# A change to a kernel

A Trainium2 kernel in raw Bass. Each change is traced through the code before it is run; then its result is given, and at the end why.

## The inputs

From the reference program:

~~~python
kernel_name = 'mk_flamingo_gated_d1_seqx_r4_ab3ac4'
~~~

The reference program's inputs, by name, type and shape:

~~~text
x: float32 [4, 512, 512]
ctx_2048: float32 [4, 512, 512]
g_xattn: float32 [1]
g_ffn: float32 [1]
L0_ffn_Wg: float32 [512, 8]
L0_ffn_w1: float32 [8, 512, 2048]
L0_ffn_w2: float32 [8, 2048, 512]
~~~

## The kernel

This version passes the check below. Parts that the changes do not touch are left out, as marked.

~~~python
from contextlib import ExitStack
import concourse.bass as bass
from concourse import mybir
F32 = mybir.dt.float32
F16 = mybir.dt.float16
BF16 = mybir.dt.bfloat16
I32 = mybir.dt.int32
ALU = mybir.AluOpType
ACT = mybir.ActivationFunctionType
X = mybir.AxisListType.X
P = 128
B, T, D = 4, 512, 512
E, F = 8, 2048
S = B * T
C = 640
MT = T // P
NT = S // P
KD = D // P
NF = F // P
NS = C // P
WIDE = 512
FULL = WIDE // P
REST = C - WIDE
PART = 32
PARTS = REST // PART
ORDER = [0, 1, FULL, 2, 3]
EPS = 1e-5
FP8_MAX = 448.0
ACT_EPS, W_EPS = 1e-4, 1e-6
EXPONENT = 0x7F800000
HALF_BIAS = 0x1FC00000
SNAP = 2.0 ** 20 * (1.0 + 2.0 ** -6)
SNAP_MIN = 1.5 * 2.0 ** 14 * (1.0 + 2.0 ** -6)
JC = KD * MT
GROUPS = ((0, 8), (8, 12), (12, 16))
NORMS = ((0, 4), (4, 8), (8, 12), (12, 15), (15, 16))
# ... lines 37 to 43 stand in the diff
def need(eng, sem, value):
    if not isinstance(value, int) or value > 0:
        eng.wait_ge(sem, value)
def alone(eng, sem):
    eng.sem_inc(sem, 1)
class Chain:
    def __init__(self, eng, sem, base, steps):
        self.eng, self.sem, self.base, self.steps, self.n = eng, sem, base, steps, 0
    def step(self, ins):
        ins.then_inc(self.sem, 1)
        self.n += 1
        self.eng.wait_ge(self.sem, self.base + self.n)
    def end(self):
        assert self.n == self.steps, (self.n, self.steps)
def build(nc, x, ctx_in, g_xattn, g_ffn, wg, w1, w2, out, xsplit, lists):
    with ExitStack() as stack:
        def sb(name, shape, dt):
            return stack.enter_context(nc.sbuf_tensor(name, shape, dt))
        def ps(name, shape, dt):
            return stack.enter_context(nc.psum_tensor(name, shape, dt))
        def sem(name):
            return stack.enter_context(nc.semaphore(name))
        x_t = x.rearrange("b (m p) d -> p (b m) d", p=P)
        ctx_t = ctx_in.rearrange("b (k p) n -> b p k n", p=P)
        out_t = out.rearrange("b (m p) d -> b p m d", p=P)
        out_rows = out.rearrange("b t d -> (b t) d")
        xsplit_t = xsplit.rearrange("(b m p) c -> b p m c", p=P, m=MT)
        w1_t = w1.rearrange("e (k p) f -> e p k f", p=P)
        w2_t = w2.rearrange("e (f p) d -> e p f d", p=P)
        lists_t = lists.rearrange("(e s p) c -> e p s c", p=P, s=NS)
        lists_flat = lists.rearrange("(p r) c -> p (r c)", p=P)
        wg_t = wg.rearrange("(k p) e -> p k e", p=P)
        w1_stage = sb("w1_stage", [P, KD, F], F32)
        w2_stage = sb("w2_stage", [P, NF, D], F32)
        w1_split = sb("w1_split", [P, 2, KD, F], F16)
        KB = 256
        region = sb("region", [P, 102 * KB], F32)
        def cut(start_kib, kib, dt=F32):
            piece = region[:, start_kib * KB:(start_kib + kib) * KB]
            return piece if dt == F32 else piece.bitcast(dt)
        w2_split = cut(0, 32, F16).rearrange("p (h f d) -> p h f d", h=2, f=NF)
        hidden = cut(32, 32, F16).rearrange("p (h f c) -> p h f c", h=2, f=NF)
        hidden_rest = cut(64, 8, F16).rearrange("p (h f r c) -> p h f r c", h=2, r=PARTS, f=NF)
        rest_rows = cut(64, 8, F16).rearrange("p (h n) -> p h n", h=2)[:, :, 0:NF * PART]
        xT = cut(72, 10, F16).rearrange("p (j c) -> p j c", j=2 * KD)
        x_slots = cut(82, 10, F16).rearrange("p (s c) -> p s c", s=NS)
        acc = cut(92, 10).rearrange("p (s d) -> p s d", s=NS)
        x_all = cut(0, 32).rearrange("p (i d) -> p i d", i=NT)
        xq = [cut(40, 8), cut(32, 8)]
        ctx_late = [cut(48, 8), cut(56, 8)]
        xqT_odd = cut(64, 8)
        xn = cut(72, 8).rearrange("p (m d) -> p m d", m=MT)
        xn_split = cut(80, 8, F16).rearrange("p (m h d) -> p m h d", m=MT, h=2)
        xnT = cut(88, 8).rearrange("p (m k t) -> p m k t", m=MT, k=KD)
        logits, prob, chosen, pos = (
# ... lines 99 to 105 stand in the diff
            small[:, 3 * P + j * B * JC:3 * P + (j + 1) * B * JC].rearrange("p (b j) -> p b j", b=B) for j in range(4))
        c_all, x_top, x_safe = (small[:, 5 * P + j * JC:5 * P + (j + 1) * JC] for j in range(3))
        c_top = small[:, 6 * P:6 * P + JC]
        warm = small[:, 7 * P:7 * P + 2]
        rooms = w1_split[:, :, :, :].rearrange("p h k f -> p (h k f)").bitcast(F32)
        def room(start_kib, kib, dt=F32):
            piece = rooms[:, start_kib * KB:(start_kib + kib) * KB]
            return piece if dt == F32 else piece.bitcast(dt)
        xqT = [room(0, 8), xqT_odd]
        x_mag = room(8, 4, BF16)
        unread = room(28, 4, BF16)
        c_mag = [room(12, 4, BF16), room(16, 4, BF16)]
        w2_rooms = w2_stage[:, :, :].rearrange("p f d -> p (f d)")
        ctx = [w2_rooms[:, 0:8 * KB], w2_rooms[:, 8 * KB:16 * KB]] + ctx_late
# ... lines 120 to 125 stand in the diff
        gains = sb("gains", [P, 2], F32)
        tanhs = sb("tanhs", [P, 2], F32)
        bn = sb("bn", [P, MT, 6], F32)
        mv = sb("mv", [P, MT, 2], F32)
        neg_mean = sb("neg_mean", [P, 2, MT], F32)
        var_eps = sb("var_eps", [P, 2, MT], F32)
        std = sb("std", [P, 2, MT], F32)
        std2 = sb("std2", [P, MT], F32)
        rstd = sb("rstd", [P, MT], F32)
        bn2 = sb("bn2", [P, 2, MT, 6], F32)
        mv2 = sb("mv2", [P, NT, 2], F32)
        shift = sb("shift", [P, NT], F32)
        var_eps2 = sb("var_eps2", [P, NT], F32)
        std_b = sb("std_b", [P, NT], F32)
        std2_b = sb("std2_b", [P, NT], F32)
        rstd_b = sb("rstd_b", [P, NT], F32)
        squares = sb("squares", [P, 2, KD], F32)
        norms = sb("norms", [P, 2], F32)
        chosen16 = sb("chosen16", [P, NT, E], F16)
        loads = sb("loads", [P, E], I32)
        row_a = sb("row_a", [P, NT], F32)
        codes = sb("codes", [P, NT, E], F32)
        first_code = sb("first_code", [P, E], F32)
        marks = sb("marks", [P, NT, 3], F16)
        notes = sb("notes", [P, 2, NT, 2], F32)
        goals = sb("goals", [P, 2, NT], I32)
        code_of = sb("code_of", [P, 2, NT], F32)
# ... lines 153 to 176 left out
        mm1 = [ps(f"mm1_{i}", [P, 2, 512], F32) for i in range(2)]
        mm2 = [ps(f"mm2_{i}", [P, D], F32) for i in range(2)]
        marks_ps = ps("marks_ps", [P, 512], F32)
        xT_ps = ps("xT_ps", [P, 2 * KD, P], F16)
        def products(f):
            return mm1[0][:, f % 2, :]
        rest1 = mm1[1][:, 0, :].rearrange("p (f c) -> p f c", f=NF)
        rest1_flat = mm1[1][:, 0, :]
        rest_turns = xT_ps[:, :, :].rearrange("p (h j) t -> p h j t", h=2)
        rest2 = mm1[1][:, 1, :]
        rest_idle = mm1[0][:, 0, 0:E]
        turn_xs = [mm1[0][:, i, :].rearrange("p (k t) -> p k t", k=KD) for i in range(2)]
        turn_ns = [mm1[1][:, i, :].rearrange("p (k t) -> p k t", k=KD) for i in range(2)]
        prod = [mm2[0][:, :], mm2[1][:, :]]
        rest_columns = cut(64, 8, F16).rearrange("p (h n) -> p h n", h=2)
        w2_rows = cut(0, 32, F16).rearrange("p (h n) -> p h n", h=2)
        def rest_piece(h, c):
            if c == 0:
                return rest_rows[:, h, :].rearrange("p (f c) -> p f c", f=NF)
            return hidden_rest[:, h, :, c, :]
        def group_of(i):
            return [i0 <= i < i1 for i0, i1 in GROUPS].index(True)
        def norm_of(i):
            return [i0 <= i < i1 for i0, i1 in NORMS].index(True)
        def logits_of(g):
            return late_logit_ps if g == 2 else logit_ps
        def xqT_of(b):
            return xqT[b % 2].rearrange("p (m k t) -> p m k t", m=MT, k=KD)
        xT_banks = [xT_ps, mm2[0][:, :].bitcast(F16).rearrange("p (j t) -> p j t", j=2 * KD)]
        spare_ps = xT_ps[:, :, :].rearrange("p j t -> p (j t)").bitcast(F32)
        logit_ps = spare_ps[:, 0:NT * E].rearrange("p (i e) -> p i e", i=NT)
# ... lines 208 to 214 stand in the diff
                return cut(32, 8, F16)[:, i * C:(i + 1) * C]
            return cut(48, 16, F16)[:, (i - FIRST_KEPT) * C:(i - FIRST_KEPT + 1) * C]
        found_ps = marks_ps[:, 0:NS * 3].rearrange("p (s c) -> p s c", s=NS)
        names = """consts_in w1_in0 w1_in1 w1_in2 w1_in3 w2_in0 w2_in1
        w2_in2 w2_in3 rows_out split_out const_base consts tanh_ready prep
        var1 std1_ready centred x_up_ready x_mag_ready x_rounded xT_turned xqT_ready
        ctop ctop_turned ctop_diag ctop_all c_kept c_up_ready c_mag_ready c_rounded
        squared summed sums_read prod_done prod_read rows_new var2 std2_ready norm_scale xn_ready xn_hi
        xnT_turned xnT_ready logits_done logits_read exp_in exp_out chosen_ready rows_found gates_found placed place_read loads_ready first_list listed
        notes_ready zeros_in lists_out entries_in pool_passed dve_passed pe_passed onehot_ready found_done found_read idx_ready
        peak1_in peak1_out peak2_in peak2_out scale1_ready scale2_ready scaling
        peaked now_ready w1_hi w1_lo w2_hi w2_lo mm1_done hidden_hi hidden_done mm2_done combined
        turned_slots sp_passed rest_first rest_turned rest_kept rest_more rest_hi rest_lo rest2_done rest2_read rest_sum""".split()
        q = {n: sem(n) for n in names}
        x_in = [sem(f"x_in{b}") for b in range(B)]
        ctx_in_sem = [sem(f"ctx_in{b}") for b in range(B)]
        w1_in = [q[f"w1_in{k}"] for k in range(KD)]
        w2_in = [q[f"w2_in{k}"] for k in range(KD)]
        x_upped = [sem(f"x_upped{b}") for b in range(B)]
        xq_ready = [sem(f"xq_ready{b}") for b in range(B)]
        c_upped = [sem(f"c_upped{b}") for b in range(B)]
        c_ready = [sem(f"c_ready{b}") for b in range(B)]
        split_ready = [sem(f"split_ready{b}") for b in range(B)]
        x_got = [sem(f"x_got{s}") for s in range(NS)]
        acc_got = [sem(f"acc_got{s}") for s in range(NS)]
        xT_in = [sem(f"xT_in{s}") for s in range(NS)]
        rows_back = [sem(f"rows_back{s}") for s in range(NS)]
# ... lines 242 to 245 left out
        def _(sp):
            for b in range(B):
# ... lines 248 to 271 left out
            for b in range(B):
# ... lines 273 to 294 left out
        def _(pool):
# ... lines 296 to 298 left out
            for t, v in ((ident32, 0.0), (ident16, 0.0), (before, 0.0), (ones16, 1.0), (ones32, 1.0), (lower_e, 0.0),
# ... lines 300 to 304 left out
            for t in (ident32, ident16):
# ... lines 306 to 311 left out
            nc.gpsimd.iota(slot_iota[:, :], [[1, C]], base=1, channel_multiplier=0,
# ... lines 313 to 381 left out
            pool.wait_ge(q["split_out"], 32 * B)
# ... lines 383 to 385 left out
            pool.wait_ge(q["rows_out"], 16 * B)
# ... lines 387 to 411 left out
        def _(pe):
# ... lines 413 to 418 left out
            def spread_tops(b):
                pe.wait_ge(q["ctop_diag"], b + 1)
                pe.matmul(spread_ps, ones32[0:JC, :], c_most_diag, start=True, stop=True).then_inc(q["ctop_all"], 1)
# ... lines 422 to 430 left out
            def attend(b, ms=range(MT)):
                for m in ms:
# ... lines 433 to 435 left out
                    need(pe, q["prod_read"], i - len(prod) + 1)
                    for k in range(KD):
                        mm = pe.matmul(prod[i % len(prod)], xqT_of(b)[:, m, k, :], ctx[b][:, k * T:(k + 1) * T],
                                       start=(k == 0), stop=(k == KD - 1))
                    mm.then_inc(q["prod_done"], 1)
            def turn_norm(b, ms=range(MT)):
                for m in ms:
                    i = b * MT + m
                    pe.wait_ge(q["xn_ready"], i + 1)
                    if i == 0:
                        pe.wait_ge(q["sums_read"], 1)
                    need(pe, q["xnT_ready"], i - 1)
                    for k in range(KD):
                        mm = pe.transpose(turn_ns[m % 2][:, k, :], xn[:, m, k * P:(k + 1) * P], ident32[:, :])
                    mm.then_inc(q["xnT_turned"], 1)
            def router(b, ms=range(MT)):
                for m in ms:
                    i = b * MT + m
                    g = group_of(i)
                    if g == 2:
                        pe.wait_ge(q["xqT_ready"], NT)
                    else:
                        pe.wait_ge(q["c_kept"], B)
                        need(pe, q["logits_read"], min(g, 2))
                    pe.wait_ge(q["xnT_ready"], i + 1)
                    if i == 0:
                        pe.wait_ge(q["consts_in"], 48)
                    for k in range(KD):
                        mm = pe.matmul(logits_of(g)[:, i, :], xnT[:, m, k, :], wg_sb[:, k, :],
                                       start=(k == 0), stop=(k == KD - 1))
# ... lines 466 to 472 stand in the diff
                    pe.wait_ge(q["xqT_ready"], NT)
                else:
                    pe.wait_ge(q["place_read"], g)
                for j in range(*GROUPS[g]):
                    pe.matmul(place_ps[:, j, :], before[:, :], chosen16[:, j, :], start=(j == 0), stop=False,
                              skip_group_check=True)
                    mm = pe.matmul(place_ps[:, j + 1:NT + 1, :], ones16[:, :],
                                   chosen16[:, j:j + 1, :].broadcast_to([P, NT - j, E]), start=False,
                                   stop=(j == NT - 1), skip_group_check=True)
# ... lines 482 to 489 stand in the diff
                                       start=(i == 0 and s == 0), stop=(i == NT - 1), skip_group_check=True)
                    mm.then_inc(q["found_done"], 1)
            def find_gates():
                pe.wait_ge(q["first_list"], 1)
                pe.wait_ge(q["rows_found"], 1)
                for i in range(NT):
                    for s in range(NS):
                        mm = pe.matmul(found_ps[:, s, 1:3], first_onehot(i)[:, s * P:(s + 1) * P], marks[:, i, 1:3],
                                       start=False, stop=(i == NT - 1), skip_group_check=True)
                mm.then_inc(q["gates_found"], 1)
            def turn_slots(s, into):
                pe.wait_ge(x_got[s], 16)
                if s >= 2:
                    pe.wait_ge(xT_in[s - 2], 16)
# ... lines 504 to 514 stand in the diff
            spread_tops(1)
            turn_tops(2)
            spread_tops(2)
            turn_x(0, [0])
            turn_x(0, [1])
            turn_x(0, [2])
            turn_x(0, [3])
            attend(0, [0])
            turn_x(1, [0])
            attend(0, [1])
            attend(0, [2])
            attend(0, [3])
            attend(1, [0])
            turn_x(1, [1])
            sums(0)
            turn_tops(3)
            turn_x(1, [2])
            turn_x(1, [3])
            attend(1, [1])
            turn_x(2, [0])
            attend(1, [2])
            turn_x(2, [1])
            spread_tops(3)
            turn_norm(0, [0])
            turn_norm(0, [1])
            attend(1, [3])
            turn_norm(0, [2])
            turn_norm(0, [3])
            router(0, [0])
            turn_x(2, [2])
            attend(2, [0])
            router(0, [1])
            turn_x(2, [3])
            attend(2, [1])
            router(0, [2])
            attend(2, [2])
            turn_norm(1, [0])
            turn_norm(1, [1])
            attend(2, [3])
            router(0, [3])
            router(1, [0])
            router(1, [1])
            turn_x(3, [0])
            turn_x(3, [1])
            turn_norm(1, [2])
            turn_norm(1, [3])
            attend(3, [0])
# ... lines 562 to 568 stand in the diff
            router(1, [3])
            turn_norm(2, [1])
            attend(3, [3])
            router(2, [0])
            turn_norm(2, [2])
            turn_norm(2, [3])
            router(2, [1])
            router(2, [2])
            router(2, [3])
            turn_norm(3, [0])
            turn_norm(3, [1])
            turn_norm(3, [2])
            turn_norm(3, [3])
            place(0)
            router(3, [0])
            router(3, [1])
            place(1)
            router(3, [2])
            router(3, [3])
            find_rows(0, 6)
            find_rows(6, 8)
            find_rows(8, 12)
            place(2)
            find_rows(12, 16)
# ... lines 593 to 598 stand in the diff
            def first_rest(c):
                with nc.tensor.Fori(0, NF) as f:
                    for k in range(KD):
                        for wh, xh in PASSES:
                            pe.matmul(rest1_flat[:, bass.ds(f * PART, PART)], w1_split[:, wh, k, bass.ds(f * P, P)],
                                      xT[:, xh * KD + k, bass.ds(c * PART + WIDE, PART)],
                                      start=(k == 0 and wh + xh == 0), stop=(k == KD - 1 and wh == 1))
            def second_rest(f, first):
                for hh, wh in PASSES:
                    pe.matmul(rest2, rest_columns[:, hh, bass.ds(f * P, P)], w2_rows[:, wh, bass.ds(f * D, D)],
                              start=(first and hh + wh == 0), stop=(hh == 1), skip_group_check=True)
            def first_rows():
                wide = F // PARTS
                for k in range(KD):
                    for wh, xh in PASSES:
                        for g in range(PARTS):
                            mm = pe.matmul(rest1_flat[PART * g:PART * (g + 1), :], xT[:, xh * KD + k, WIDE:WIDE + PART],
                                           w1_split[:, wh, k, wide * g:wide * (g + 1)],
                                           start=(k == 0 and wh + xh == 0), stop=(k == KD - 1 and wh == 1))
                return mm
            def turn_rows():
                for hh in range(2):
                    for j in range(NF // PARTS):
                        mm = pe.transpose(rest_turns[:, hh, j, :], rest_rows[:, hh, P * j:P * (j + 1)], ident16[:, :])
                return mm
            def second(e, s, last, first=0, end=NF, extra=None):
                if first == 0:
                    pe.wait_ge(q["combined"], e * NS + (1 if s < 2 else ORDER.index(s - 2) + 2))
                for f in range(first, end):
# ... lines 628 to 630 left out
                    for hh, wh in PASSES:
                        mm = pe.matmul(mm2[s % 2][:, :], hidden[:, hh, f, s * P:(s + 1) * P], w2_split[:, wh, f, :],
# ... lines 633 to 635 left out
            def bump(name):
                pe.matmul(rest2[:, 0:E], ident16[:, :], ones16[:, 0:E], start=True, stop=True).then_inc(q[name], 1)
            def end_loop(name):
                pe.matmul(rest_idle, ident16[:, :], ones16[:, 0:E], start=True, stop=True).then_inc(q[name], 1)
# ... lines 640 to 680 left out
            def expert(e, last):
                for s in range(FULL):
                    pe.wait_ge(xT_in[s], 16 * e + 16)
                for f in range(NF):
                    pe.wait_ge(q["hidden_done"], e * NF + f + 1)
                    for k in range(KD):
                        for wh, xh in PASSES:
# ... lines 688 to 691 left out
                            mm = pe.matmul(products(f), w1_split[:, wh, k, f * P:(f + 1) * P], xT[:, xh * KD + k, 0:WIDE],
# ... lines 693 to 698 left out
                with pe.If(load <= WIDE):
                    no_rest(e, last)
                with pe.Else():
                    some_rest(e, last)
                    with pe.If(load <= WIDE + PART):
# ... lines 704 to 713 left out
        def _(act):
            def x_tile(b, m):
                return x_all[:, b * MT + m, :]
            def split_w1(n, k):
                act.wait_ge(q["scale1_ready"], n + 1)
                if isinstance(n, int):
                    if k < 2:
                        act.wait_ge(q["prod_done"], 3 * MT)
                    else:
                        act.wait_ge(q["x_rounded"], 2 * B)
                        act.wait_ge(q["c_rounded"], B)
# ... lines 725 to 771 left out
            def square(j, k):
                act.wait_ge((w1_in, w2_in)[j][k], 16)
                need(act, q["squared"], j * KD + k)
                data = (w1_stage[:, k, :], w2_stage[:, WF * k:WF * (k + 1), :].rearrange("p f d -> p (f d)"))[j]
                nc.scalar.activation(unread, data, ACT.Square, accum_out=squares[:, j, k:k + 1]).then_inc(q["squared"], 1)
# ... lines 777 to 792 left out
            def copy_norm(b, ms):
                for m in ms:
                    need(act, q["logits_done"], (b - 1) * MT + m + 1)
                    act.wait_ge(q["xnT_turned"], b * MT + m + 1)
                    nc.scalar.activation(xnT[:, m, :, :], turn_ns[m % 2], ACT.Copy).then_inc(q["xnT_ready"], 1)
# ... lines 798 to 832 left out
            square(0, 0)
# ... lines 834 to 840 left out
            square(0, 1)
            row_mag(2, 0)
            square(0, 2)
            square(0, 3)
# ... lines 845 to 855 left out
            centre(3)
            copy_turned(2, [0])
            normalise(0, [0])
            normalise(0, [1])
            copy_norm(0, [0])
            copy_turned(2, [1])
            normalise(0, [2])
            normalise(0, [3])
            copy_norm(0, [1])
            up(3, 0)
            down(2, [2])
            down(2, [3])
            halve(0, 0)
            row_mag(3, 0)
            copy_turned(2, [2])
            root(1)
            up(3, 1)
            halve(0, 1)
            copy_norm(0, [2])
            row_mag(3, 1)
            context_mag(3)
            copy_norm(0, [3])
            down(3, [0])
            normalise(1, [0])
            normalise(1, [1])
            copy_turned(2, [3])
            down(3, [1])
# ... lines 883 to 900 stand in the diff
            root(2)
            copy_turned(3, [3])
            normalise(2, [0])
            normalise(2, [1])
            normalise(2, [2])
            normalise(2, [3])
            halve(2, 0)
            root(3)
            halve(2, 1)
            keep_logits(0)
            copy_norm(2, [0])
            copy_norm(2, [1])
            split_w1(0, 1)
            copy_norm(2, [2])
            root(4)
            copy_norm(2, [3])
            normalise(3, [0])
            normalise(3, [1])
            normalise(3, [2])
            normalise(3, [3])
            copy_norm(3, [0])
            keep_logits(1)
            copy_norm(3, [1])
            copy_norm(3, [2])
# ... lines 925 to 934 stand in the diff
            first_columns(3)
            def expert(e, last):
                for f in range(NF):
                    act.wait_ge(q["mm1_done"], e * NF + f + 1)
                    nc.scalar.activation(hidden[:, 0, f, 0:WIDE], products(f), ACT.Relu).then_inc(q["hidden_hi"], 1)
                    if f == 0:
                        act.wait_ge(q["scale2_ready"], e + 1)
                    nc.scalar.activation(w2_split[:, 0, f, :], w2_stage[:, f, :], ACT.Copy,
                                         scale=w_scale[:, 1:2]).then_inc(q["w2_hi"], 1)
                for c in range(PARTS):
                    if c == 0:
                        act.wait_ge(q["rest_first"], e + 1)
                    else:
                        act.wait_ge(q["rest_more"], e * (PARTS - 1) + c)
                    act.wait_ge(q["rest_lo"], e * PARTS + c + 1)
                    nc.scalar.activation(rest_piece(0, c), rest1, ACT.Relu).then_inc(q["rest_hi"], 1)
                    if c == 0:
                        act.wait_ge(q["rest_turned"], e + 1)
                        act.wait_ge(q["rest_lo"], e * PARTS + 2)
                        for hh in range(2):
                            ins = nc.scalar.activation(
                                hidden_rest[:, hh, :, 0, :].rearrange("p (g j) c -> p g j c", g=PARTS),
                                rest_turns[:, hh, :, :].rearrange("p j (g c) -> p g j c", g=PARTS), ACT.Copy)
                        ins.then_inc(q["rest_kept"], 1)
                if not last:
                    for s in range(KD):
                        split_w1(e + 1, s)
# ... lines 962 to 965 left out
        def _(dve):
# ... lines 967 to 978 left out
            def refine(ch, var, start, work, result):
                ch.step(V.reciprocal(work, start))
                ch.step(V.tensor_tensor(work, var, work, ALU.mult))
                ch.step(V.tensor_tensor(work, start, work, ALU.add))
# ... lines 983 to 985 left out
            def row_stats(b):
# ... lines 987 to 995 left out
                V.tensor_scalar(var_eps[:, b % 2, :], mv[:, :, 1], EPS, None, ALU.add).then_inc(q["var1"], 1)
# ... lines 997 to 999 left out
            def row_scales(b):
# ... lines 1001 to 1003 left out
                prep.step(V.tensor_reduce(x_top, blocks(xq[b % 2]), X, ALU.max, apply_absolute_value=True))
# ... lines 1005 to 1010 left out
            def context_top(b):
                dve.wait_ge(ctx_in_sem[b], 16)
                need(dve, q["ctop_turned"], b)
                V.tensor_reduce(c_top, blocks(ctx[b]), X, ALU.max, apply_absolute_value=True).then_inc(q["ctop"], 1)
            def context_most(b):
# ... lines 1016 to 1018 left out
                prep.step(V.tensor_reduce(c_most, tops_ps, X, ALU.max))
# ... lines 1020 to 1033 left out
            def snap_to(data, mag):
                prep.step(V.scalar_tensor_tensor(data, mag, SNAP_MIN, data, ALU.max, ALU.add))
# ... lines 1036 to 1045 left out
                snap_back(xq[b % 2][:, half], x_mag[:, half]).then_inc(q["x_rounded"], 1)
            def residual(b, ms=range(MT)):
                for m in ms:
                    dve.wait_ge(q["prod_done"], b * MT + m + 1)
                    if b == 0 and m == 0:
                        dve.wait_ge(q["tanh_ready"], 1)
                    V.scalar_tensor_tensor(x_tile(b, m), prod[(b * MT + m) % len(prod)], tanhs[:, 0:1], x_tile(b, m),
                                           ALU.mult, ALU.add).then_inc(q["prod_read"], 1)
                    dve.wait_ge(q["prod_read"], b * MT + m + 1)
                    alone(dve, q["rows_new"])
                    last = V.bn_stats(bn2[:, b % 2, m, :], x_tile(b, m))
                prep.step(last)
            def norm_var(g):
                i0, i1 = NORMS[g]
                for i in range(i0, i1):
                    last = V.bn_aggr(mv2[:, i, :], bn2[:, i // MT % 2, i % MT, :])
                prep.step(last)
                V.tensor_scalar(var_eps2[:, i0:i1], mv2[:, i0:i1, 1], EPS, None, ALU.add).then_inc(q["var2"], 1)
            def norm_scale(g):
                tiles = slice(*NORMS[g])
                dve.wait_ge(q["std2_ready"], g + 1)
                refine(prep, var_eps2[:, tiles], std_b[:, tiles], std2_b[:, tiles], rstd_b[:, tiles])
                V.scalar_tensor_tensor(shift[:, tiles], mv2[:, tiles, 0], -1.0, rstd_b[:, tiles], ALU.mult,
                                       ALU.mult).then_inc(q["norm_scale"], 1)
            def low_rows(b, h):
                half = slice(2 * h, 2 * h + 2)
                dve.wait_ge(q["xn_hi"], 2 * b + h + 1)
                V.tensor_tensor(xn_split[:, half, 1, :], xn[:, half, :], xn_split[:, half, 0, :],
# ... lines 1074 to 1084 stand in the diff
                V.tensor_scalar(w_unscale[:, j:j + 1], u, 1.0 / NORM_TOP, None, ALU.mult)
                prep.step(V.reciprocal(w_scale[:, j:j + 1], u))
                V.tensor_scalar(w_scale[:, j:j + 1], w_scale[:, j:j + 1], NORM_TOP, None,
                                ALU.mult).then_inc(q[f"scale{j + 1}_ready"], 1)
                dve.wait_ge(q[f"scale{j + 1}_ready"], 1)
            def w_peak(n, j):
                parts = (top1, top2)[j]
                V.tensor_reduce(peak[:, j:j + 1], parts[:, :], X, ALU.max).then_inc(q[f"peak{j + 1}_in"], 1)
            def w_scales(n, j, steps):
                ch = Chain(dve, q["scaling"], steps, SCALE_STEPS)
                dve.wait_ge(q[f"peak{j + 1}_out"], n)
                u = unit[:, j:j + 1]
                ch.step(V.tensor_scalar(u, peak_all[:, j:j + 1], W_LEAST, None, ALU.max))
                ch.step(V.tensor_scalar(u.bitcast(I32), u.bitcast(I32), EXPONENT, None, ALU.bitwise_and))
                V.tensor_scalar(w_unscale[:, j:j + 1], u, 1.0 / W_TOP, None, ALU.mult)
                ch.step(V.reciprocal(w_scale[:, j:j + 1], u))
                V.tensor_scalar(w_scale[:, j:j + 1], w_scale[:, j:j + 1], W_TOP, None,
                                ALU.mult).then_inc(q[f"scale{j + 1}_ready"], 1)
                ch.end()
            def peak_w1(n, i):
                if i % (NF // KD) == 0:
                    dve.wait_ge(w1_in[i // (NF // KD)], 16 * n + 16)
                part = w1_stage[:, i // (NF // KD), :].rearrange("p (j f) -> p j f", j=NF // KD)[:, i % (NF // KD), :]
                return V.tensor_reduce(top1[:, i:i + 1], part, X, ALU.max, apply_absolute_value=True)
            def peak_w2(n, k):
                dve.wait_ge(w2_in[k], 16 * n + 16)
# ... lines 1111 to 1116 stand in the diff
            def choose(g):
                i0, i1 = GROUPS[g]
                n, tiles = i1 - i0, slice(i0, i1)
                dve.wait_ge(q["logits_read"], g + 1)
                logit = logits[:, tiles, :]
                mine, other = over(logit, E), logit.unsqueeze(2).broadcast_to([P, n, E, E])
                lower = lower_e[:, :, :].unsqueeze(1).broadcast_to([P, n, E, E])
                prep.step(V.tensor_tensor(above[:, tiles], other, mine, ALU.subtract))
                prep.step(V.scalar_tensor_tensor(equal[:, tiles], above[:, tiles], 0.0, lower, ALU.is_equal, ALU.mult))
                prep.step(V.scalar_tensor_tensor(above[:, tiles], above[:, tiles], 0.0, equal[:, tiles], ALU.is_gt, ALU.add))
                prep.step(V.tensor_reduce(chosen[:, tiles, :], above[:, tiles], X, ALU.add))
                V.tensor_scalar(chosen16[:, tiles, :], chosen[:, tiles, :], 2.0, None,
                                ALU.is_lt).then_inc(q["chosen_ready"], 1)
                prep.step(V.tensor_scalar(chosen[:, tiles, :], chosen[:, tiles, :], 2.0, None, ALU.is_lt))
            def first_places(g):
                tiles = slice(*GROUPS[g])
                dve.wait_ge(q["placed"], g + 1)
                prep.step(V.scalar_tensor_tensor(slot_now[:, tiles], place_ps[:, tiles, 0], float(C), chosen[:, tiles, 0],
                                                 ALU.is_lt, ALU.mult))
                V.scalar_tensor_tensor(slot_now[:, tiles], place_ps[:, tiles, 0], 1.0, slot_now[:, tiles], ALU.add,
                                       ALU.mult).then_inc(q["place_read"], 1)
                dve.wait_ge(q["place_read"], g + 1)
            def first_onehots(i0, i1):
                for i in range(i0, i1):
                    if i == 0:
                        dve.wait_ge(q["xT_turned"], NT)
                    elif i == FIRST_KEPT:
                        dve.wait_ge(q["prod_done"], NT)
                    V.tensor_scalar(first_onehot(i), slot_iota[:, :], slot_now[:, i:i + 1], None,
                                    ALU.is_equal).then_inc(q["onehot_ready"], 1)
            def first_rows():
                dve.wait_ge(q["found_done"], NT)
                V.tensor_scalar(row_next[:, :], found_ps[:, :, 0], -1.0, 0.0, ALU.add, ALU.max).then_inc(q["idx_ready"], 1)
                prep.step(V.tensor_scalar(empty[:, :], found_ps[:, :, 0], 0.0, SKIP, ALU.is_equal, ALU.mult))
                V.scalar_tensor_tensor(back_next[:, :], found_ps[:, :, 0], -1.0, empty[:, :], ALU.add,
                                       ALU.add).then_inc(q["rows_found"], 1)
            def places():
# ... lines 1154 to 1156 left out
                prep.step(V.scalar_tensor_tensor(codes[:, :, :], place_ps[:, 0:NT, :], 1.0,
                                                 first_code[:, :].unsqueeze(1).broadcast_to([P, NT, E]), ALU.add, ALU.add))
                prep.step(V.tensor_tensor(codes[:, :, :], codes[:, :, :], chosen[:, :, :], ALU.mult))
            def powers():
                prep.step(V.tensor_reduce(row_a[:, :], logits[:, :, :], X, ALU.max))
                V.tensor_tensor(prob[:, :, :], logits[:, :, :], over(row_a[:, :], E), ALU.subtract).then_inc(q["exp_in"], 1)
            def gates():
                dve.wait_ge(q["exp_out"], 1)
                prep.step(V.tensor_reduce(row_a[:, :], prob[:, :, :], X, ALU.add))
# ... lines 1166 to 1171 left out
            def notes_of_rows():
                prep.step(V.tensor_reduce(code_of[:, 0, :], codes[:, :, :], X, ALU.max))
                prep.step(V.tensor_reduce(code_of[:, 1, :], codes[:, :, :], X, ALU.add))
                prep.step(V.tensor_tensor(code_of[:, 1, :], code_of[:, 1, :], code_of[:, 0, :], ALU.subtract))
                for w in range(2):
# ... lines 1177 to 1179 left out
                    V.tensor_reduce(notes[:, w, :, 1], here, X, ALU.add)
                prep.step(V.tensor_scalar(unused[:, :, :], code_of[:, :, :], 0.0, 2 * SKIP, ALU.is_equal, ALU.mult))
                V.scalar_tensor_tensor(goals[:, :, :], code_of[:, :, :], -1.0, unused[:, :, :], ALU.add,
                                       ALU.add).then_inc(q["notes_ready"], 1)
            def first_gates():
# ... lines 1185 to 1187 left out
                prep.step(V.tensor_tensor(gate_next[:, :], found[:, :, 1], found[:, :, 2], ALU.add))
                prep.step(V.tensor_scalar(gate_next[:, :], gate_next[:, :], tanhs[:, 1:2], None, ALU.mult))
                prep.step(V.tensor_scalar(gate_next[:, :], gate_next[:, :], 1.0 / GATE_SCALE, None, ALU.mult))
            def list_loads():
                V.tensor_scalar(is_small[:, :], place_ps[:, NT, :], float(WIDE + PART), None, ALU.is_le)
                V.tensor_copy(loads[:, :], place_ps[:, NT, :]).then_inc(q["loads_ready"], 1)
            def read_list(n):
# ... lines 1195 to 1197 left out
                ch.step(V.tensor_scalar(row_next[:, :], entries[:, :, 0], -1.0, 0.0, ALU.add, ALU.max))
                V.scalar_tensor_tensor(back_next[:, :], entries[:, :, 0], -1.0, empty[:, :], ALU.add, ALU.add)
# ... lines 1200 to 1231 left out
            residual(0, [3])
            norm_var(0)
            round_rows(1, 1)
            round_rows(2, 0)
            round_context(2)
            residual(1, [0])
            row_stats(3)
            residual(1, [1])
            norm_scale(0)
            first_norm(0)
            context_most(3)
            row_root(3)
            row_scales(3)
            round_rows(2, 1)
            context_scales(3)
            residual(1, [2])
            residual(1, [3])
            norm_var(1)
            first_scale(0)
            norm_scale(1)
            round_rows(3, 0)
            residual(2, [0])
            residual(2, [1])
            residual(2, [2])
            round_context(3)
            residual(2, [3])
            norm_var(2)
# ... lines 1259 to 1266 stand in the diff
            norm_scale(3)
            residual(3, [3])
            norm_var(4)
            norm_scale(4)
            choose(0)
            choose(1)
            first_places(0)
            first_onehots(0, 6)
            first_onehots(6, 8)
            low_rows(3, 0)
            low_rows(3, 1)
            first_places(1)
            first_onehots(8, 12)
            choose(2)
            powers()
            first_places(2)
            first_onehots(12, 16)
            places()
            first_rows()
            list_loads()
            gates()
            notes_of_rows()
            low_w1(0, 0)
# ... lines 1290 to 1295 stand in the diff
                for f in range(NF):
                    dve.wait_ge(q["hidden_hi"], e * NF + f + 1)
                    V.scalar_tensor_tensor(hidden[:, 1, f, 0:WIDE], products(f), 0.0, hidden[:, 0, f, 0:WIDE],
                                           ALU.max, ALU.subtract).then_inc(q["hidden_done"], 1)
                    dve.wait_ge(q["w2_hi"], e * NF + f + 1)
                    V.scalar_tensor_tensor(w2_split[:, 1, f, :], w2_stage[:, f, :], w_scale[:, 1:2],
                                           w2_split[:, 0, f, :], ALU.mult, ALU.subtract).then_inc(q["w2_lo"], 1)
                    if not last:
                        ins = peak_w1(n, f)
                        if f == NF - 1:
                            ins.then_inc(q["peaked"], 1)
                            dve.wait_ge(q["peaked"], e * 2 + 1)
                            w_peak(n, 0)
                def combine(s):
                    dve.wait_ge(q["mm2_done"], e * FULL + s + 1)
                    V.scalar_tensor_tensor(acc[:, s, :], mm2[s % 2][:, :], gate_now[:, s:s + 1], acc[:, s, :],
                                           ALU.mult, ALU.add).then_inc(q["combined"], 1)
                def low_rest(c):
                    dve.wait_ge(q["rest_hi"], e * PARTS + c + 1)
                    V.scalar_tensor_tensor(rest_piece(1, c), rest1, 0.0, rest_piece(0, c),
                                           ALU.max, ALU.subtract).then_inc(q["rest_lo"], 1)
                def combine_rest():
                    dve.wait_ge(q["rest2_done"], e + 1)
                    ch = Chain(dve, q["rest_sum"], e * PARTS, PARTS)
                    ch.step(V.scalar_tensor_tensor(acc[:, FULL, :], rest2, gate_rest[:, 1:2], acc[:, FULL, :],
                                                   ALU.mult, ALU.add))
                    for g in range(PARTS):
                        ins = V.scalar_tensor_tensor(acc[0:PART, FULL, :], rest2[PART * g:PART * (g + 1), :],
                                                     gate_rest[0:PART, 0:1], acc[0:PART, FULL, :], ALU.mult, ALU.add)
# ... lines 1325 to 1370 left out
def kernel(**inputs):
# ... lines 1372 to 1380 left out
    args.append(nc.dram_tensor("out_0", (B, T, D), F32, kind="ExternalOutput").ap())
# ... lines 1382 to 1385 left out
~~~

## The check

Each version is built for the chip and then run in the instruction-level simulator with its race detector on. The run must end, and the outputs must be finite and agree with the reference within bounds. A version can fail by a data race, a semaphore race, a deadlock, NaN or inf, wrong values, a read of memory that it has not written, or a refusal by the build. The simulator fills memory that was never written with NaN and refuses most reads of bytes that still belong to an earlier tile.

## Change 1, to the kernel above

~~~diff
--- before.py
+++ after.py
@@ -37,7 +37,8 @@
 FIRST_KEPT = 6
 W_TOP = 32.0
 NORM_TOP = 1024.0
-W_LEAST = 2.0 ** -60
+W_LEAST = 2.0 ** -100
+NORM_LEAST = 2.0 ** -60
 GATE_SCALE = 2.0 ** 14
 SKIP = 4096.0
 FREE_NOTES = 4
@@ -99,7 +100,6 @@
             cut(96, 2)[:, j * NT * E:(j + 1) * NT * E].rearrange("p (i e) -> p i e", i=NT) for j in range(4))
         small = cut(98, 4)
         ident32 = small[:, 0:P]
-        ones32 = small[:, P:2 * P]
         c_most_diag = small[0:JC, 2 * P:2 * P + JC]
         c_most = small[0:JC, 2 * P + JC:2 * P + JC + 1]
         c_deq, c_up, x_deq, x_up = (
@@ -120,6 +120,7 @@
         ident16 = sb("ident16", [P, P], F16)
         before = sb("before", [P, P], F16)
         ones16 = sb("ones16", [P, P], F16)
+        ones32 = sb("ones32", [P, P], F32)
         lower_e = sb("lower_e", [P, E, E], F32)
         slot_iota = sb("slot_iota", [P, C], F16)
         wg_sb = sb("wg_sb", [P, KD, E], F32)
@@ -208,7 +209,7 @@
         tops_ps = spare_ps[0:JC, NT * E:NT * E + P]
         spread_ps = spare_ps[:, NT * E + P:NT * E + P + JC]
         place_ps = mm1[0][:, 0, 0:(NT + 1) * E].rearrange("p (i e) -> p i e", i=NT + 1)
-        sums_ps = (mm1[1][:, 0, 0:KD], marks_ps[:, 0:KD])
+        sums_ps = mm1[1][:, 0, 0:KD]
         late_logit_ps = mm1[0][:, 1, 0:NT * E].rearrange("p (i e) -> p i e", i=NT)
         def first_onehot(i):
             if i < FIRST_KEPT:
@@ -466,7 +467,9 @@
                     mm.then_inc(q["logits_done"], 1)
             def sums(j):
                 pe.wait_ge(q["squared"], (j + 1) * KD)
-                pe.matmul(sums_ps[j], ones32, squares[:, j, :], start=True, stop=True).then_inc(q["summed"], 1)
+                if j == 1:
+                    pe.wait_ge(q["xnT_ready"], NT)
+                pe.matmul(sums_ps, ones32[:, :], squares[:, j, :], start=True, stop=True).then_inc(q["summed"], 1)
             def place(g):
                 pe.wait_ge(q["chosen_ready"], g + 1)
                 if g == 0:
@@ -482,8 +485,6 @@
                 mm.then_inc(q["placed"], 1)
             def find_rows(i0, i1):
                 for i in range(i0, i1):
-                    if i == 0:
-                        pe.wait_ge(q["sums_read"], 2)
                     pe.wait_ge(q["onehot_ready"], i + 1)
                     for s in range(NS):
                         mm = pe.matmul(found_ps[:, s, 0:1], first_onehot(i)[:, s * P:(s + 1) * P], marks[:, i, 0:1],
@@ -504,11 +505,6 @@
                 for j in range(2 * KD):
                     mm = pe.transpose(into[:, j, :], x_slots[:, s, j * P:(j + 1) * P], ident16[:, :])
                 mm.then_inc(q["turned_slots"], 1)
-            def keep_busy(n):
-                pe.wait_ge(q["sums_read"], 2)
-                pe.wait_ge(q["prod_read"], B * MT)
-                for _ in range(n):
-                    pe.matmul(mm2[1][:, :], ident16[:, :], slot_iota[:, 0:WIDE], start=True, stop=True)
             turn_tops(0)
             spread_tops(0)
             turn_tops(1)
@@ -562,7 +558,6 @@
             attend(3, [1])
             turn_x(3, [2])
             turn_x(3, [3])
-            sums(1)
             router(1, [2])
             attend(3, [2])
             turn_norm(2, [0])
@@ -593,6 +588,7 @@
             find_gates()
             turn_slots(0, xT_banks[0])
             turn_slots(1, xT_banks[1])
+            sums(1)
             turn_slots(2, xT_banks[0])
             turn_slots(3, xT_banks[1])
             PASSES = ((0, 0), (0, 1), (1, 0))
@@ -883,18 +879,14 @@
             copy_norm(1, [0])
             normalise(1, [2])
             copy_norm(1, [1])
-            square(1, 0)
             normalise(1, [3])
             split_w1(0, 0)
-            square(1, 1)
             copy_turned(3, [0])
-            square(1, 2)
             copy_turned(3, [1])
             halve(1, 0)
             halve(1, 1)
             down(3, [2])
             down(3, [3])
-            square(1, 3)
             copy_norm(1, [2])
             copy_turned(3, [2])
             copy_norm(1, [3])
@@ -925,10 +917,14 @@
             copy_norm(3, [3])
             halve(3, 0)
             halve(3, 1)
+            square(1, 0)
+            square(1, 1)
             keep_logits(2)
             exponents()
             split_w1(0, 2)
             split_w1(0, 3)
+            square(1, 2)
+            square(1, 3)
             first_columns(0)
             first_columns(1)
             first_columns(2)
@@ -1074,11 +1070,11 @@
                                 ALU.subtract).then_inc(split_ready[b], 1)
             def first_norm(j):
                 dve.wait_ge(q["summed"], j + 1)
-                V.tensor_reduce(norms[:, j:j + 1], sums_ps[j], X, ALU.add).then_inc(q["sums_read"], 1)
+                V.tensor_reduce(norms[:, j:j + 1], sums_ps, X, ALU.add).then_inc(q["sums_read"], 1)
                 dve.wait_ge(q["sums_read"], j + 1)
             def first_scale(j):
                 u = unit[:, j:j + 1]
-                prep.step(V.tensor_scalar(u, norms[:, j:j + 1], W_LEAST * W_LEAST, None, ALU.max))
+                prep.step(V.tensor_scalar(u, norms[:, j:j + 1], NORM_LEAST * NORM_LEAST, None, ALU.max))
                 prep.step(V.tensor_scalar(u.bitcast(I32), u.bitcast(I32), 1, None, ALU.logical_shift_right))
                 prep.step(V.tensor_scalar(u.bitcast(I32), u.bitcast(I32), float(HALF_BIAS), None, ALU.add))
                 prep.step(V.tensor_scalar(u.bitcast(I32), u.bitcast(I32), EXPONENT, None, ALU.bitwise_and))
@@ -1111,6 +1107,8 @@
                 return V.tensor_reduce(top2[:, k:k + 1], w2_stage[:, WF * k:WF * (k + 1), :].rearrange(
                     "p f d -> p (f d)"), X, ALU.max, apply_absolute_value=True)
             def low_w1(n, k):
+                if isinstance(n, int) and k == KD - 1:
+                    dve.wait_ge(q["squared"], 2 * KD)
                 dve.wait_ge(q["w1_hi"], n * KD + k + 1)
                 V.scalar_tensor_tensor(w1_split[:, 1, k, :], w1_stage[:, k, :], w_scale[:, 0:1], w1_split[:, 0, k, :],
                                        ALU.mult, ALU.subtract).then_inc(q["w1_lo"], 1)
@@ -1259,8 +1257,6 @@
             round_rows(3, 1)
             residual(3, [0])
             norm_scale(2)
-            first_norm(1)
-            first_scale(1)
             residual(3, [1])
             residual(3, [2])
             norm_var(3)
@@ -1290,6 +1286,8 @@
             low_w1(0, 1)
             low_w1(0, 2)
             low_w1(0, 3)
+            first_norm(1)
+            first_scale(1)
             first_gates()
             def expert(e, last):
                 n = e + 1
~~~

### Trace

1. Hunks in order.
- `W_LEAST` becomes 2^-100; new `NORM_LEAST` is 2^-60.
- `ones32` leaves `small` (inside `cut(98, 4)`) and becomes its own [128,128] F32 SBUF tensor, 512 B per partition.
- `sums_ps` is now one place, `mm1[1][:, 0, 0:KD]`; the `marks_ps` half goes.
- `sums(1)` gains a wait `xnT_ready >= NT`.
- `find_rows` loses its wait on `sums_read` 2.
- `keep_busy` is deleted.
- On PE, `sums(1)` moves from after `turn_x(3, [3])` to between `turn_slots(1, ...)` and `turn_slots(2, ...)`.
- On ScalarE, `square(1, 0..3)` move to after `halve(3, 1)` and after `split_w1(0, 3)`.
- `first_norm` reads the single `sums_ps`; `first_scale` uses `NORM_LEAST`.
- `low_w1` gains a wait `squared >= 8` for an int `n` and k == 3.
- On DVE, `first_norm(1)` and `first_scale(1)` move to after `low_w1(0, 3)`.

2. Constants. `first_scale` takes the maximum with 2^-120, the same number as before, above the least fp32 normal. In `w_scales`, `u >= 2^-100`; its reciprocal is at most 2^100, times `W_TOP` 32 gives 2^105, and `u / 32` is at least 2^-105. All are finite fp32. Had `first_scale` kept `W_LEAST * W_LEAST` the floor would be 2^-200, zero in fp32; the new name avoids that.

3. Does `ones32` hold ones when `sums(1)` reads it late? At its old place it lay in KiB 98 to 102 of `region`, inside `acc = cut(92, 10)`, which later receives gathered rows. The new tensor has no overlay. The writer is the Pool loop `for t, v in ((ident32, 0.0), (ident16, 0.0), ... (ones32, 1.0), (lower_e, 0.0),`, still under the same name. That tuple already mixes AP slices (`ident32`) and tensors (`ident16`, `lower_e`), so a tensor there is of a kind already handled. The uses are `ones32[0:JC, :]` and `ones32[:, :]`, both legal slices of a tensor. The consts wait on PE is left out, but `spread_tops(0)` reads the same tensor long before. Stationary fp32 [128,128] against moving fp32 [128,4] gives [128,4] in one bank.

4. Space. The big tensors are 32 + 32 + 32 + 102 = 198 KiB. The printed small ones from `ident16` to `code_of` add about 4.9 KB, and `ones32` 512 B. Against the roughly 208 KiB the Trainium skill's SBUF page calls usable, about 4.8 KB is left for declarations in lines 153 to 176, which are left out. The total cannot be formed; the growth is small.

5. `unread` is `room(28, 4, BF16)`. `w1_split` holds 2*4*2048*2 B = 32 KiB, so KiB 28 to 32 are exactly `w1_split[:, 1, 3, :]`. Can a late square trample finished low weights? Writers there are the squares on ScalarE and `low_w1(0, 3)` on DVE. `split_w1(0, k)` for the high halves belongs to KiB 0 to 16, and `low_w1(0, 0..2)` to 16 to 28. The new `dve.wait_ge(q["squared"], 2 * KD)` holds `low_w1(0, 3)` until count 8, that is all four of j=0 and all four of j=1. Between squares, `need(act, q["squared"], j * KD + k)` waits 4, 5, 6, 7 in turn, so their writes to `unread` and the counts are serial. PE reads of those weights follow the DVE write. That overlap is ordered.

6. The squares' input. `square(1, k)` waits `w2_in[k] >= 16` and reads `w2_stage[:, 4k:4k+4, :]`. `ctx[0]` and `ctx[1]` occupy the first 16 KiB of `w2_stage`; the load that replaces them is on SP, in left-out lines, and moving a reader later does not loosen it. The refill for the next expert must follow the w2 splits: the low ones come on DVE in `expert(0)`, after the `squared >= 8` wait, so a refill gated on `w2_lo` follows the squares.

7. PSUM bank `mm1[1][:, 0]`. Before `sums(1)`, `turn_ns[0]` transposes use it for even m, and ScalarE reads it in `copy_norm`, each incrementing `xnT_ready`. The sixteenth is tile 15; waiting for 16 covers tile 14, the last even one. `sums(0)` was read before, since `turn_norm(0, [0])` waits `sums_read` 1. `start=True` makes a fresh write. So no reader is alive when `sums(1)` writes.

8. Who writes that bank next, while DVE may still be in `first_norm(1)`? `turn_slots(2)` and `(3)` go to `xT_ps` and `mm2[0]`; `products(f)` go to `mm1[0]`; `rest2` is the other bank of `mm1[1]`. `rest1` is written in the branches that follow the f loop of `expert`. In that loop PE waits `hidden_done >= e * NF + f + 1`, which must at the last f depend on DVE's `hidden[:, 1, f, ...]` operations (the starting count is in left-out code). DVE issues these after `first_norm(1)`, which itself ends with `dve.wait_ge(q["sums_read"], j + 1)`, so the read is complete. The bank is safe.

9. The removed wait in `find_rows`. It guarded `marks_ps[:, 0:KD]`, formerly the second sum. No sum goes there now, and `found_ps` starts with `start=(i == 0 and s == 0)`. As an ordering of DVE progress it was weaker than `onehot_ready >= 1`, which comes later on DVE than the old `first_norm(1)`. `keep_busy` has no printed call, so its deletion takes nothing visible with it.

10. Could the new waits close a cycle? ScalarE reaches `square(1, 2)` after `keep_logits(2)` (PE `router(3, [3])`, before `place(2)`), `exponents()` (DVE `powers()`), and `split_w1(0, 2..3)` (scale1, rounding). None needs `summed` 2. PE reaches `sums(1)` after `find_gates` and two slot turns. These need `rows_found`, `first_list` and `x_got[0..1]`: `idx_ready` and `rows_found` come from DVE `first_rows()`, before the `low_w1` run. The incrementer of `first_list` is not printed; `first_gates()` is the consumer end of the found gates, and PE needs `marks` from before it. DVE at `low_w1(0, 3)` waits for the squares, then at `first_norm(1)` for `sums(1)`. `first_columns(0)` on ScalarE comes after `square(1, 3)`, and `turn_slots(2)`, which waits `xT_in[0]`, comes after `sums(1)`. The chain is squares, sum, norm, with no arrow back.

11. Consumers of the scale. ScalarE in `expert` waits `scale2_ready >= e + 1` at f == 0, before the first `w2_split` write. DVE uses `w_scale[:, 1:2]` after its own `scale2_ready` wait. The `prep` chain has the same number of steps, merely reordered. Whether the unseen Pool waits refer to a `prep` value cannot be told from the print.

12. Weighing. The riskiest new access is the late square output in `unread` over `w1_split[:, 1, 3, :]`, closed by `dve.wait_ge(q["squared"], 2 * KD)`; next is the shared bank, closed by `pe.wait_ge(q["xnT_ready"], NT)`. Remaining doubt lies in left-out Pool waits and the space sum. The forecast is that the version passes.

Verdict before the run: it passes the check (chance of passing: 86 in 100).

### Result

The version passed the check. It also gave the right result on a Trainium2 chip.

## Why change 1 passed

A near version failed with a data race:

~~~text
RaceCondition: Single-core race (core 0)
WRITE(region) without proper synchronization with prior op READ(region) which is PE instruction #474, but this WRITE is only synchronized with PE instructions through #377. The current op is SDMA packets on SWDGE queue 0 (qPoolDynamic) engines 0,1,2,3,4,5,6,7,8,9,10,11,12,13,14,15 (#12 on engine 0).
Prior Instruction I-1200 :  PE Matmult wait:S[xnT_ready]>=16 out=[dt.float32@mm1_1_set:[[1024, 128], [1, 4]]] in=[dt.float32@squares_set+4:[[8, 128], [1, 4]], dt.float32@region_set+25216:[[26112, 128], [1, 128]]] start_tensor_calc=True stop_tensor_calc=True tile_size=(128, 128) tile_position=(0, 0)  update:S[summed]++1
[cut]
~~~

From that version to this one:

~~~diff
--- before.py
+++ after.py
@@ -101,5 +101,4 @@
         small = cut(98, 4)
         ident32 = small[:, 0:P]
-        ones32 = small[:, P:2 * P]
         c_most_diag = small[0:JC, 2 * P:2 * P + JC]
         c_most = small[0:JC, 2 * P + JC:2 * P + JC + 1]
@@ -122,4 +121,5 @@
         before = sb("before", [P, P], F16)
         ones16 = sb("ones16", [P, P], F16)
+        ones32 = sb("ones32", [P, P], F32)
         lower_e = sb("lower_e", [P, E, E], F32)
         slot_iota = sb("slot_iota", [P, C], F16)
@@ -470,5 +470,5 @@
                 if j == 1:
                     pe.wait_ge(q["xnT_ready"], NT)
-                pe.matmul(sums_ps, ones32, squares[:, j, :], start=True, stop=True).then_inc(q["summed"], 1)
+                pe.matmul(sums_ps, ones32[:, :], squares[:, j, :], start=True, stop=True).then_inc(q["summed"], 1)
             def place(g):
                 pe.wait_ge(q["chosen_ready"], g + 1)
~~~

The change moves `sums(1)` on PE from before `router(1, [2])` to between `turn_slots(1, ...)` and `turn_slots(2, ...)`. The easiest break is its stationary operand.

In the old layout `ones32 = small[:, P:2 * P]` lies in `cut(98, 4)`, at element 98 * 256 + 128 = 25216 of `region`. `acc = cut(92, 10)` starts at 23552 with 512 elements a slot, so its slot 3 covers 25088 to 25599 and contains `ones32`.

The near version kept that place. Its message shows the Matmult reading `region_set+25216` after `S[xnT_ready]>=16`. A write to `region` by the SWDGE queue was ordered with PE only through #377, while the read is #474. The write is likely the gather into `acc` slot 3; the message does not name its bytes.

`ones32 = sb("ones32", [P, P], F32)` prevents this: the late read no longer touches `region`. The rule, from the message, is that a write must be ordered after an earlier read of the same memory.

In the passing kernel before the change, `ones32` stood in `small` too. There `sums(1)` came before `find_rows`, which feeds `found_done` and then `idx_ready`; the gather's own wait is not printed, so that protection is likely.

The late `unread` writes are kept ahead of `low_w1(0, 3)` by `dve.wait_ge(q["squared"], 2 * KD)`, and the sum's bank is guarded by `pe.wait_ge(q["xnT_ready"], NT)`.

The trace in hindsight. Step 3 decided it: it saw the old place "inside `acc = cut(92, 10)`, which later receives gathered rows" and found no overlay at the new one. The near run bears that out, although the last step ranked `unread` and the shared bank as riskier.



The pass settles the open space sum of step 4 for the build. It also shows no deadlock or semaphore fault in this run, which step 10 (`first_list`'s incrementer unseen) and step 11 (Pool waits unseen) could only argue. Step 6 (w2 refill gating) and step 8 (the starting count of `hidden_done`) also rested on left-out lines. The right result on the chip is the separate run given above.

To carry over. When an instruction is moved later on its queue, compute the byte range of each operand that is a view of a shared region and check which later DMA writes there, and whether that DMA is ordered after the new position.
